# A change to a kernel

A Trainium2 kernel in raw Bass. Each change is traced through the code before it is run; then its result is given, and at the end why.

## The inputs

The reference program's inputs, by name, type and shape:

~~~text
x: float32 [1250, 512]
src: int32 [20000]
dst: int32 [20000]
edge_attr_8: float32 [20000, 8]
edge_type_2: int32 [20000]
edge_weight: float32 [20000]
L0_gnn_weight: float32 [512, 512]
L0_gnn_bias: float32 [512]
L1_gnn_basis1: float32 [30, 512, 512]
L1_gnn_att1: float32 [2, 30]
L1_gnn_gate_w1: float32 [2, 512, 1]
L1_gnn_root1: float32 [512, 512]
L1_gnn_bias1: float32 [512]
L1_gnn_basis2: float32 [30, 512, 512]
L1_gnn_att2: float32 [2, 30]
L1_gnn_gate_w2: float32 [2, 512, 1]
L1_gnn_root2: float32 [512, 512]
L1_gnn_bias2: float32 [512]
L2_gnn_W: float32 [512, 512]
L2_gnn_b: float32 [512]
L3_gnn_Wq: float32 [512, 512]
L3_gnn_bq: float32 [512]
L3_gnn_Wk: float32 [512, 512]
L3_gnn_bk: float32 [512]
L3_gnn_Wv: float32 [512, 512]
L3_gnn_bv: float32 [512]
L3_gnn_Wo: float32 [512, 512]
L3_gnn_bo: float32 [512]
~~~

## The kernel

This version passes the check below. Parts that the changes do not touch are left out, as marked.

~~~python
from contextlib import ExitStack
import concourse.bass as bass
from concourse import mybir
F32 = mybir.dt.float32
F16 = mybir.dt.float16
BF16 = mybir.dt.bfloat16
I32 = mybir.dt.int32
ALU = mybir.AluOpType
ACT = mybir.ActivationFunctionType
AX = mybir.AxisListType
P = 128
NODES = 1250
NT = -(-NODES // P)
NN = NT * P
D = 512
FT = D // P
EDGES = 20000
EC = 125
CH = EDGES // EC
# ... lines 20 to 26 left out
CW = 32
TT = NN // CW
MA = 4
MH = CW * MA
PIECES = [(0, 512), (512, 1024), (1024, NN)]
HOTS = 8
FIXED = 4
MORE = 2
BIG = 1e30
QUADS = 2
RB = 256
# ... lines 38 to 41 left out
REAL = [(0, 512), (512, 1024), (1024, NODES)]
MIXES = P // 4
BC = 8
GC = 2
# ... lines 46 to 54 left out
M0 = 8
def gnn_resnorm(nc, a, out):
    ctx = ExitStack()
    with ctx:
        def sb(name, shape, dt):
            return ctx.enter_context(nc.sbuf_tensor(name, shape, dt))
        def sem(name):
            return ctx.enter_context(nc.semaphore(name))
# ... lines 63 to 65 left out
        sup_d = dram("sup_d", (P, 2, NT, D), F16)
        w_d = [dram(f"w_d{i}", (RELS * FT, P, 2, D), F16) for i in range(2)]
        tab_d = dram("tab_d", (1, TT), I32)
        key_d = dram("key_d", (1, EDGES), F32)
        max_d = dram("max_d", (QUADS, NT * 4, P), F16)
# ... lines 71 to 73 left out
        R1 = sb("R1", [P, 2 * NT * NN], F16)
        R2 = sb("R2", [P, NT * NN], F32)
        R3 = sb("R3", [P, RELS * FT * NN], F32)
        W = sb("W", [P, 3, FT, D], F32)
        ident = sb("ident", [P, P], F32)
        ident16 = sb("ident16", [P, P], F16)
        ones = sb("ones", [P, P], F32)
        ones16 = sb("ones16", [P, P], F16)
        b16 = sb("b16", [P, 2, D], F16)
        attbd = sb("attbd", [P, 2, RELS, FT], F32)
        stat = sb("stat", [P, 16], F32)
        gw16 = sb("gw16", [P, 2, 2, FT, RELS], F16)
        gate = sb("gate", [P, NT, RELS], F32)
        qkb = sb("qkb", [DK, 2, HEADS], F32)
        w_b = W[:, :, :, :].rearrange("p a b c -> p (a b c)")
# ... lines 89 to 91 left out
        r3 = R3[:, :]
        CT = R1[:, :].rearrange("p (r k n) -> p r k n", r=2, k=NT)
        A16 = r2.bitcast(F16).rearrange("p (q k n) -> p q k n", q=2, k=NT)
        own = XX[:, :].bitcast(F16).rearrange("p (c m w) -> p c m w", c=CH, m=MA)
        hot = r3[:, 0:HOTS * NN // 2].bitcast(F16).rearrange("p (s r) -> p s r", s=HOTS)
        stage16 = r3[:, HOTS * NN // 2:HOTS * NN // 2 + 4 * NN // 2].bitcast(F16).rearrange("p (s r) -> p s r", s=4)
        assert HOTS * NN // 2 == NT * D and NT * D + FT * D <= RELS * FT * NN
        o = 0
        def in_w(n):
            nonlocal o
# ... lines 102 to 117 stand in the diff
            o += n
            assert o <= NT * NN
            return r1f[:, o - n:o]
        src_i = tmp(CH).bitcast(I32)
        dst_i = tmp(CH).bitcast(I32)
        typ_i = tmp(CH).bitcast(I32)
        wgt = tmp(CH)
        dcm_i = tmp(2 * EC).bitcast(I32).rearrange("p (g e) -> p g e", g=2)
        dcm = tmp(2 * EC).rearrange("p (g e) -> p g e", g=2)
        ext = tmp(4)
        diag4 = tmp(4 * HALF).rearrange("p (q c) -> p q c", q=4)
        crow = tmp(4 * HALF)
        ramp = tmp(CH)
        inside = tmp(CH)
        cond = tmp(CH)
        val = tmp(CH)
        bound = tmp(2)
        lohi = tmp(2)
        tabi = tmp(3).bitcast(I32)
        upper = tmp(TT)
        attin = tmp(2 * RELS)
        jmask = tmp(FT)
        jp = tmp(2)
        jpi = tmp(2).bitcast(I32)
        visits = tmp(1)
        rowf = tmp(CH)
        parts_i = tmp(CH).bitcast(I32)
        parts = tmp(CH)
        part_col = tmp(CH)
# ... lines 147 to 152 stand in the diff
            "p (g h q n) -> p g h q n", g=2, q=2, h=2)
        XTP = r3[:, 0:NT * D].rearrange("p (k f n) -> p k f n", k=NT, f=FT)
        W0P = r3[:, NT * D:NT * D + FT * D].rearrange("p (f n) -> p f n", f=FT)
        o = 0
        eq = r2[:, o:o + CH * CW // 2].bitcast(F16).rearrange("p (c w) -> p c w", c=CH)
        o += CH * CW // 2
        valA = r2[:, o:o + CH * MA // 2].bitcast(F16).rearrange("p (c m) -> p c m", m=MA)
        o += CH * MA // 2
        brow = r2[:, o:o + 2 * D].rearrange("p (a n) -> p a n", a=2)
        assert o + 2 * D <= NT * NN - 16 * D
        XT16 = XX[:, NT * D:].bitcast(F16).rearrange("p (q f n) -> p q f n", q=2, f=FT)
        W16 = w_b.bitcast(F16).rearrange("p (s q f n) -> p s q f n", s=3, q=2, f=FT)
        SUP = r3[:, 0:NT * D].bitcast(F16).rearrange("p (q k f) -> p q k f", q=2, k=NT)
        Z = r3.bitcast(F16).rearrange("p (r q k f) -> p r q k f", r=RELS, q=2, k=NT)
        def four(region, at):
            return region[:, at:at + 4 * D].rearrange("p (t n) -> p t n", t=4)
# ... lines 169 to 175 stand in the diff
        def BASIS(m):
            return BASIS_FIRST[m % 4] if m < M0 else BASIS_1[m % 4] if m < MIXES else BASIS_2[m % 2]
        def WST(m):
            return (wst_first if m < M0 else wst_1 if m < MIXES else wst_2)[:, m // 2 % 2, :, :, :]
        def whole(at):
# ... lines 181 to 186 left out
        bhl = r2[:, o:o + BC * HEADS].bitcast(F16).rearrange("p (c m) -> p c m", c=BC)
        o += BC * HEADS
        bramp = r2[:, o:o + GC * EC // 2].bitcast(F16)
        BM = r2[:, 0:GC * BC * EC // 2].bitcast(F16).rearrange("p (c e) -> p c e", c=BC)
        BMW = r2[:, GC * BC * EC // 2:GC * BC * EC].bitcast(F16).rearrange("p (c e) -> p c e", c=BC)
        BK = r2[:, FT * D:FT * D + 2 * BC * EC].rearrange("p (s n) -> p s n", s=2)
        o = FT * D
        def tmp2(n):
            nonlocal o
            o += n
            assert o <= 2 * FT * D
# ... lines 198 to 206 left out
        def kept(n):
            nonlocal o
            o += n
            assert o <= NT * NN
# ... lines 211 to 217 left out
        first = kept(BC)
# ... lines 219 to 230 left out
        def halves(region, slot, n):
            return region[0:n, slot * HEADS * NN // 2:(slot + 1) * HEADS * NN // 2].bitcast(F16).rearrange(
# ... lines 233 to 235 left out
        KHL = halves(r3, 0, P)
        KH = halves(r3, 1, DK + 1)
# ... lines 238 to 242 left out
        mxT = r1f[:, o1 + 160:o1 + 160 + P].bitcast(F16).rearrange("p (q n) -> p q n", q=QUADS)
# ... lines 244 to 248 left out
        assert o1 + QUADS * RB <= half
        nmask = r1f[:, half:2 * half].bitcast(BF16).rearrange("p (i n) -> p i n", i=NT)
        o2 = HEADS * NN
        junk = r2[:, o2:o2 + NN // 2].bitcast(F16)
        negative = r2[0:DK, o2 + NN // 2 + P:o2 + NN // 2 + P + DK // 2].bitcast(F16)
        yT = XT
        BW = 4 * RB
        BR = [w_b[:, 0:2 * BW], w_b[:, 2 * BW:4 * BW], r1f[:, half:half + 2 * BW]]
        ER = r1f[:, half + 2 * BW:half + 6 * BW].rearrange("p (s n) -> p s n", s=4)
        assert 6 * BW <= half
        NB = len(BR)
        Wo = W[:, 2, :, :]
        PS = ctx.enter_context(nc.psum_tensor("PS", [P, 8, 512], F32))
        def mm_out(b, n, m=P):
            return PS[0:m, b, 0:n]
# ... lines 264 to 273 left out
        zero_out = sem("zero_out")
        own_made = sem("own_made")
        hot_made = sem("hot_made")
        more_made = sem("more_made")
        more_used = sem("more_used")
# ... lines 279 to 288 stand in the diff
        jmask_made = sem("jmask_made")
        attbd_made = sem("attbd_made")
        minus_made = sem("minus_made")
        x_in = sem("x_in")
        xtp_in = [sem(f"xtp_in{i}") for i in range(2)]
# ... lines 294 to 303 left out
        wl_made = sem("wl_made")
# ... lines 305 to 387 left out
        def tile_ranges(eng, t4):
            ap = tab[:, bass.ds(t4 * 4, 4)]
            _, vals = nc.values_load_multi_w_load_instructions(ap, engines=(eng.engine,), min_val=0,
                                                                max_val=2 ** 31 - 1)
            ranges = []
            for p in vals:
                first = within((p >> 8) & 255, 0, CH - FIXED - 1)
                end = within(first + (p & 255) + FIXED, FIXED + 1, CH)
                ranges.append((first, end, eng.snap(p >> 16)))
            return ranges
        def flat(ap):
            return ap.rearrange("p a b -> p (a b)")
# ... lines 400 to 419 left out
        def TURNED(i):
            return PS[:, 2 * (i % 3):2 * (i % 3) + 2, :].rearrange("p a b -> p (a b)").bitcast(F16)
        def mixes_of(i):
            return range(min(M0 + 3 * i, MIXES), min(M0 + 3 * i + 3, MIXES))
        def MIXED(m):
            return 2 if m % 2 == 0 else 5 if m < M0 else 0 if m < MIXES else 1
        def bias_at(n):
            return b16[32 * (n % 4):32 * (n % 4) + 2, n // 4, :], ones16[32 * (n % 4):32 * (n % 4) + 2, :]
        def width(rb):
            return min(RB, NODES - rb * RB)
        @block.sync
        def _(sp):
# ... lines 432 to 442 left out
            for n, name in enumerate(BIASES):
                sp.dma_start(brow[32 * (n % 4):32 * (n % 4) + 2, n // 4, :],
                             a[name].rearrange("(u n) -> u n", u=1).broadcast_to([2, D])).then_inc(small_in, 16)
            def load_basis(m):
                layer, s = divmod(m, MIXES)
                landed = basis2_in[m % 2] if layer else basis_in[m % 4]
                sp.dma_start(BASIS(m).rearrange("p c n -> p (c n)"), a[f"basis{layer + 1}_s"][s]).then_inc(landed, 16)
            def mixed(m):
                ahead = 2 if m >= MIXES else 4
                if m % MIXES < MIXES - ahead:
                    sp.wait_ge(w_done, m + 1)
                    load_basis(m + ahead)
            sp.wait_ge(tab_out, 1)
            sp.dma_start(tab_d[0, :].rearrange("(t k) -> t k", k=1), tabi[0:TT, 0:1]).then_inc(tab_out, 16)
            sp.wait_ge(tab_out, 17)
            sp.dma_start(tab, tab_d).then_inc(tab_in, 16)
            for m in range(M0 - 4):
                mixed(m)
            for lo in (0, NT // 2):
                sp.wait_ge(sup_made, lo + NT // 2)
# ... lines 463 to 480 stand in the diff
                        sp.dma_start(W16[:, r, q, :, :],
                                     w_d[layer][FT * r:FT * (r + 1), :, q, :].rearrange("j p n -> p j n")).then_inc(
                                         w_in[layer], 16)
            def load_whole(n, name):
# ... lines 485 to 496 stand in the diff
            weights_in(0)
            sp.wait_ge(o_done, NT)
            load_whole(0, "root1")
            sp.dma_start(bdst_c[0:HALF, :, :], a["dst_c"].rearrange("(g c) e -> c g e", g=2)).then_inc(b_in, 16)
            sp.dma_start(bsrc_c[0:HALF, :, :], a["src_c"].rearrange("(g c) e -> c g e", g=2)).then_inc(b_in, 16)
# ... lines 502 to 504 left out
            for m in range(2):
                load_basis(MIXES + m)
# ... lines 507 to 516 left out
            for i in range(NT):
                sp.wait_ge(bm_made, i + 1)
                load_keys(i + 2)
                if i < 8:
                    for m in range(4):
                        mixed(MIXES + 4 * i + m)
            sp.wait_ge(w_stored, 64 * MIXES)
# ... lines 524 to 572 left out
        def _(pool):
# ... lines 574 to 578 left out
            pool.iota(jpi[:, 0:1], [[0, 1]], base=0, channel_multiplier=1).then_inc(const, 1)
            pool.memset(ident[:, :], 0.0).then_inc(const, 1)
            pool.memset(ident16[:, :], 0.0).then_inc(const, 1)
# ... lines 582 to 586 left out
            for m in (ident, ident16):
                pool.affine_select(out=m[:, :], in_=m[:, :], compare_op=ALU.not_equal, fill=1.0,
                                   base=0, pattern=[[-1, P]], channel_multiplier=1).then_inc(const, 1)
            pool.affine_select(out=upper, in_=upper, compare_op=ALU.is_ge, fill=0.0,
                               base=0, pattern=[[1, TT]], channel_multiplier=-1).then_inc(const, 1)
            pool.memset(zero, 0.0).then_inc(zero_made, 1)
            pool.wait_ge(zero_made, 1)
            def zeros(n):
                cells = bias_d[0:DUMP, :].rearrange("(n p s) h -> n p (s h)", n=ZF, p=P)
                if n < ZS:
                    pool.dma_start(cells[n].rearrange("p (a b) -> p a b", b=NN),
                                   zero.rearrange("p (u n) -> p u n", u=1).broadcast_to([P, 2, NN])).then_inc(
# ... lines 599 to 616 left out
            pool.iota(bramp, [[-1, GC * EC]], base=GC * EC, channel_multiplier=0,
                      allow_small_or_imprecise_dtypes=True).then_inc(bramp_made, 1)
            pool.wait_ge(zero_out, 16 * ZF)
            for b in range(BATCHES):
# ... lines 621 to 624 left out
                for c in range(b * BC, (b + 1) * BC):
                    if c and c % GC == 0:
                        pool.wait_ge(scattered, 16 * c)
                    pool.indirect_dma_start(bias_d, bass.IndirectOffsetOnAxis(ap=idx[0:EC, c:c + 1], axis=0),
                                            attr[0:EC, c, :], None, bounds_check=DUMP + GC * P - 1, oob_is_err=True,
                                            compute_op=ALU.add).then_inc(scattered, 16)
# ... lines 631 to 633 left out
        def _(dve):
            V = nc.vector
            chain = [0]
            def step(ins):
                chain[0] += 1
                ins.then_inc(vs, 1)
                dve.wait_ge(vs, chain[0])
# ... lines 641 to 646 stand in the diff
            V.memset(PS[:, 2, :], 0.0)
            V.memset(PS[:, 5, :], 0.0).then_inc(ps_zero, 1)
            dve.wait_ge(ends_in, 16)
            step(V.tensor_copy(dcm[0:HALF, :, :], dcm_i[0:HALF, :, :]))
            V.tensor_reduce(ext[0:HALF, 0:2], dcm[0:HALF, :, :], AX.X, ALU.min)
            step(V.tensor_reduce(ext[0:HALF, 2:4], dcm[0:HALF, :, :], AX.X, ALU.max))
# ... lines 653 to 655 left out
            step(V.tensor_scalar(flat(base[0:EC, :, :]), iota16[0:EC, 0:TT], float(NN), None, ALU.mult))
            V.tensor_scalar(bound[0:TT, 0:1], pidx[0:TT, :], float(CW), None, ALU.mult)
            step(V.tensor_scalar(bound[0:TT, 1:2], pidx[0:TT, :], float(CW), float(CW - 1), ALU.mult, ALU.add))
            step(V.tensor_scalar(ramp[0:TT, :], iota16[0:TT, 0:CH], -1.0, float(CH), ALU.mult, ALU.add))
            dve.wait_ge(ext_t, 1)
            step(V.tensor_copy(crow[0:TT, :], mm_out(0, 4 * HALF, TT)))
            step(V.tensor_scalar(inside[0:TT, :], crow[0:TT, 0:CH], bound[0:TT, 1:2], None, ALU.is_le))
            step(V.scalar_tensor_tensor(cond[0:TT, :], crow[0:TT, CH:2 * CH], bound[0:TT, 0:1], inside[0:TT, :],
                                        ALU.is_ge, ALU.mult))
            step(V.tensor_tensor(val[0:TT, :], cond[0:TT, :], ramp[0:TT, :], ALU.mult))
            step(V.tensor_reduce(lohi[0:TT, 0:1], val[0:TT, :], AX.X, ALU.max))
            step(V.tensor_scalar(lohi[0:TT, 0:1], lohi[0:TT, 0:1], -1.0, float(CH), ALU.mult, ALU.add))
            step(V.tensor_scalar(lohi[0:TT, 0:1], lohi[0:TT, 0:1], float(CH - FIXED - 1), None, ALU.min))
            step(V.tensor_scalar(ramp[0:TT, :], iota16[0:TT, 0:CH], 1.0, None, ALU.add))
            step(V.tensor_tensor(val[0:TT, :], cond[0:TT, :], ramp[0:TT, :], ALU.mult))
            step(V.tensor_reduce(lohi[0:TT, 1:2], val[0:TT, :], AX.X, ALU.max))
            step(V.scalar_tensor_tensor(lohi[0:TT, 1:2], lohi[0:TT, 0:1], float(FIXED + 1), lohi[0:TT, 1:2], ALU.add, ALU.max))
            V.scalar_tensor_tensor(visits[0:TT, :], lohi[0:TT, 1:2], -float(FIXED), lohi[0:TT, 0:1], ALU.add,
                                   ALU.subtract).then_inc(ready, 1)
# ... lines 675 to 677 left out
            step(V.tensor_scalar(parts_i[0:EC, :], part_col[0:EC, :], 1.0 / CW, None, ALU.mult))
            step(V.tensor_copy(parts[0:EC, :], parts_i[0:EC, :]))
            step(V.scalar_tensor_tensor(part_col[0:EC, :], parts[0:EC, :], -float(CW), part_col[0:EC, :], ALU.mult,
                                        ALU.add))
            for test, by in ((ALU.is_lt, -1.0), (ALU.is_ge, 1.0)):
                edge = 0.0 if by < 0 else float(CW)
                step(V.tensor_scalar(over[0:EC, :], part_col[0:EC, :], edge, by, test, ALU.mult))
                step(V.tensor_tensor(parts[0:EC, :], parts[0:EC, :], over[0:EC, :], ALU.add))
                step(V.scalar_tensor_tensor(part_col[0:EC, :], over[0:EC, :], -float(CW), part_col[0:EC, :], ALU.mult,
                                            ALU.add))
            step(V.scalar_tensor_tensor(key[0:EC, :], parts[0:EC, :], float(NN), rowf[0:EC, :], ALU.mult, ALU.add))
# ... lines 689 to 691 left out
            step(V.tensor_tensor(valA[0:EC, :, 2], wgt[0:EC, :], valA[0:EC, :, 3], ALU.subtract))
            dve.wait_ge(ext_t, 2)
            step(V.tensor_tensor(bound[0:TT, 0:1], PS[0:TT, 3, 0:1], lohi[0:TT, 1:2], ALU.subtract))
            step(V.tensor_scalar(bound[0:TT, 0:1], bound[0:TT, 0:1], float(CH), None, ALU.add))
            V.tensor_copy(tabi[0:TT, 0:1], bound[0:TT, 0:1])
            V.tensor_copy(tabi[0:TT, 1:2], lohi[0:TT, 0:1])
            step(V.tensor_copy(tabi[0:TT, 2:3], visits[0:TT, :]))
            for k in range(2):
                step(V.tensor_scalar(tabi[0:TT, 0:1], tabi[0:TT, 0:1], 8, None, ALU.logical_shift_left))
                step(V.tensor_tensor(tabi[0:TT, 0:1], tabi[0:TT, 0:1], tabi[0:TT, k + 1:k + 2], ALU.bitwise_or))
            V.tensor_copy(inside[0:TT, 0:1], visits[0:TT, :]).then_inc(tab_out, 1)
            step(V.tensor_tensor(eq[0:EC, :, :],
                                 part_col[0:EC, :].rearrange("p (c u) -> p c u", u=1).broadcast_to([EC, CH, CW]),
                                 iota16[0:EC, 0:CW].rearrange("p (u w) -> p u w", u=1).broadcast_to([EC, CH, CW]),
                                 ALU.is_equal))
            V.tensor_copy(rowf[0:EC, 0:1], rowf[0:EC, 0:1]).then_inc(ready, 1)
            V.tensor_tensor(own[0:EC, 0:CH, :, :],
                            eq[0:EC, 0:CH, :].rearrange("p c (u w) -> p c u w", u=1).broadcast_to(
                                [EC, CH, MA, CW]),
                            valA[0:EC, 0:CH, :].rearrange("p c (m u) -> p c m u", u=1).broadcast_to(
# ... lines 712 to 753 stand in the diff
            step(V.tensor_reduce(lowrow, ident[:, :].rearrange("p (g u) -> p g u", u=32)[:, :, 1], AX.X, ALU.add))
# ... lines 755 to 772 stand in the diff
                                PS[:, 6 + i % 2, :].rearrange("p (a b) -> p a b", a=FT),
                                XT16[:, 0, :, i * P:(i + 1) * P], ALU.subtract).then_inc(xt_made, 1)
            def mixed_low(m):
                h = m % 2
                dve.wait_ge(wh_made, m + 1)
                V.tensor_tensor(WST(m)[:, h, 1, :], mm_out(MIXED(m), D), WST(m)[:, h, 0, :],
                                ALU.subtract).then_inc(wl_made, 1)
            def split_low(n):
                src, slot = SPLITS[n]
                dve.wait_ge(w16h_made, n + 1)
                V.tensor_tensor(W16[:, slot, 1, :, :], src, W16[:, slot, 0, :, :], ALU.subtract).then_inc(w16_made, 1)
            def norm(s, i):
                dve.wait_ge(o_done, s * NT + i + 1)
                z = mm_out(4 + i % 2, D)
                x = X[:, i, :]
                if s == 3:
                    V.scalar_tensor_tensor(x, z, dis[:, i:i + 1], x, ALU.mult, ALU.add).then_inc(o_used, 1)
                else:
                    V.tensor_tensor(x, z, x, ALU.add).then_inc(o_used, 1)
# ... lines 792 to 796 left out
                V.tensor_scalar(x, x, mv[:, 0:1], rstd, ALU.subtract, ALU.mult).then_inc(x_made, 1)
                dve.wait_ge(x_made, NORMS[s] * NT + i + 1)
            def z_low(s, k):
                for r in range(ZRELS[s]):
# ... lines 801 to 803 left out
                    V.scalar_tensor_tensor(Z[:, r, 1, k, :], mm_out(zi % 2, D), scale, Z[:, r, 0, k, :], ALU.mult,
                                           ALU.subtract).then_inc(zl_made, 1)
            dve.wait_ge(x_in, 16)
            for i in range(NT):
                for m in mixes_of(i):
# ... lines 809 to 815 left out
            for k in range(1, NT):
                z_low(1, k)
                if k == 2:
# ... lines 819 to 821 left out
                    V.scalar_tensor_tensor(bdf[0:HALF, :, :], bdf[0:HALF, :, :], float(NN), bsf[0:HALF, :, :],
                                           ALU.mult, ALU.add).then_inc(keyc_made, 1)
                    V.tensor_copy(bkey[0:EC, :], bdst_t[0:EC, :])
                    step(V.tensor_copy(btf[0:EC, :], bsrc_t[0:EC, :]))
                    V.scalar_tensor_tensor(bkey[0:EC, :], bkey[0:EC, :], float(NN), btf[0:EC, :],
                                           ALU.mult, ALU.add).then_inc(bkey_made, 1)
# ... lines 828 to 840 left out
                if k == 7:
                    dve.wait_ge(bmb_done, 1)
                    V.tensor_tensor(attr[0:EC, :, :], attr[0:EC, :, :],
                                    PS[0:EC, 6, 0:HEADS].rearrange("p (u h) -> p u h", u=1).broadcast_to(
                                        [EC, CH, HEADS]), ALU.subtract).then_inc(bdiff_made, 1)
            def matched(b, lows=()):
# ... lines 847 to 851 left out
                four = [EC, BC // GC, GC, GC * EC]
# ... lines 853 to 868 left out
                V.scalar_tensor_tensor(bhl[0:EC, :, HEADS:], attr[0:EC, cs, :], BSCALE, bhl[0:EC, :, 0:HEADS],
                                       ALU.mult, ALU.subtract).then_inc(bhl_made, 1)
# ... lines 871 to 881 left out
            def summed_low(b):
                cs = slice(b * BC, (b + 1) * BC)
                dve.wait_ge(bsh_made, b + 1)
                V.tensor_tensor(attr[0:EC, cs, :],
                                PS[0:EC, 0, 0:16 * BC].rearrange("p (c m) -> p c m", c=BC)[:, :, HEADS:],
                                attr[0:EC, cs, :], ALU.add).then_inc(bsl_made, 1)
# ... lines 888 to 900 left out
            def summed_counts(i):
# ... lines 902 to 905 left out
                V.tensor_tensor(blk, blk, ident16[:, :], ALU.add).then_inc(csum_made, 1)
# ... lines 907 to 916 left out
            V.tensor_copy(degs, PS[:, 3, 32:32 + NT]).then_inc(deg_copied, 1)
# ... lines 918 to 927 left out
            V.tensor_scalar(negative, ident16[0:DK, 0:DK], -1.0, None, ALU.mult).then_inc(negative_made, 1)
            for i in range(NT):
                norm(3, i)
                blk = CT[:, 0, i, i * P:(i + 1) * P]
                V.tensor_tensor(blk, blk, ident16[:, :], ALU.subtract).then_inc(loops_out, 1)
# ... lines 933 to 938 left out
            def neighbours(i):
                dve.wait_ge(mt_done, i + 1)
                V.tensor_scalar(nmask[:, i, 0:NODES], TURNED(i)[:, 0:NODES], 0.0, -BIG, ALU.is_equal, ALU.mult).then_inc(
# ... lines 942 to 954 left out
            def max_turned(q):
                dve.wait_ge(mxt_done, q + 1)
                V.tensor_scalar(mxT[0:NT * 4, q, :], mm_out(BANK_OF("m", q), P, NT * 4), -1.0 / MSCALE, None, ALU.mult).then_inc(
# ... lines 958 to 986 left out
            def inverted(rb, q, half):
                lo, hi = half * RB // 2, min((half + 1) * RB // 2, width(rb))
                dve.wait_ge(den_read, rb + 1)
                V.reciprocal(rden[:, q, lo:hi], rden[:, q, lo:hi]).then_inc(rden_made, 1)
# ... lines 991 to 998 left out
            def residual(i):
                dve.wait_ge(p_done, i + 1)
                V.tensor_tensor(X[:, i, :], mm_out(7, D), X[:, i, :], ALU.add).then_inc(r_made, 1)
# ... lines 1002 to 1032 left out
        def _(act):
            S = nc.scalar
            for i in range(2):
                act.dma_start(attin[0:BJ, RELS * i:RELS * (i + 1)], a[f"att{i + 1}_r"]).then_inc(att_in, 16)
            for i in range(2):
                lo, hi = i * NT // 2, (i + 1) * NT // 2
                act.dma_start(XTP[:, lo:hi, :, :].rearrange("p k f n -> p (k f n)"),
                              a["xt"][:, lo * D:hi * D]).then_inc(xtp_in[i], 16)
# ... lines 1041 to 1044 left out
            for j in range(4):
                act.sem_inc(stored[j], 48)
            act.sem_inc(evicted, 2)
            act.wait_ge(jmask_made, 1)
            act.wait_ge(att_in, 32)
            for i in range(2 * RELS):
                ins = S.activation(attbd[0:BJ, i // RELS, i % RELS, :], jmask[0:BJ, :], ACT.Copy,
                                   scale=attin[0:BJ, i:i + 1])
            ins.then_inc(attbd_made, 1)
            def mix_stored(g):
                layer, s = 2 * g // MIXES, 2 * g % MIXES
                act.wait_ge(wl_made, 2 * g + 2)
                for c in range(4):
                    dst = w_d[layer].rearrange("j (s c) q n -> c j s q n", c=4)
                    act.dma_start(dst[c, :, s:s + 2, :, :],
                                  WST(2 * g)[32 * c:32 * c + RELS * FT, :, :, :]).then_inc(w_stored, 16)
            def first_high(i):
                act.wait_ge(sup_done, i + 1)
                S.activation(SUPS[:, 0, i, :], mm_out(6 + i % 2, D), ACT.Copy).then_inc(suph_made, 1)
            def first_low(i):
                act.wait_ge(sup_less, i + 1)
                S.activation(SUPS[:, 1, i, :], mm_out(6 + i % 2, D), ACT.Copy).then_inc(sup_made, 1)
            def first_mix_high(m):
# ... lines 1068 to 1070 left out
                S.activation(WST(m)[:, m % 2, 0, :], mm_out(MIXED(m), D), ACT.Copy).then_inc(wh_made, 1)
            def first_mix_low(m):
                act.wait_ge(w_less, m + 1)
                S.activation(WST(m)[:, m % 2, 1, :], mm_out(MIXED(m), D), ACT.Copy).then_inc(wl_made, 1)
                if m % 2:
                    mix_stored(m // 2)
            for i in range(NT + 1):
                if i < NT:
                    first_high(i)
                if i >= 1:
                    first_low(i - 1)
                if i >= 2:
                    if i - 2 < M0:
                        first_mix_high(i - 2)
                    if i >= 3:
# ... lines 1086 to 1116 stand in the diff
                             PS[:, 6 + i % 2, :].rearrange("p (a b) -> p a b", a=FT), ACT.Copy).then_inc(xth_made, 1)
            def mixed_high(m):
                g, h = m // 2, m % 2
                if h == 0 and m % MIXES >= 4:
                    act.wait_ge(w_stored, 64 * (g - 1))
                act.wait_ge(w_done, m + 1)
                S.activation(WST(m)[:, h, 0, :], mm_out(MIXED(m), D), ACT.Copy).then_inc(wh_made, 1)
                if h == 0 and m % MIXES and m != M0:
                    mix_stored(g - 1)
            def split_high(n):
# ... lines 1127 to 1130 left out
                elif n in (2, 3):
                    act.wait_ge(zz_done, Z0[3])
                elif n == 4:
                    act.wait_ge(o_done, 3 * NT)
                elif n == 5:
                    act.wait_ge(zz_done, Z0[3] + NT)
                S.activation(W16[:, slot, 0, :, :], src, ACT.Copy).then_inc(w16h_made, 1)
            def deviation(s, i):
                act.wait_ge(var_made, NORMS[s] * NT + i + 1)
                S.activation(std, mv[:, 1:2], ACT.Sqrt, bias=eps).then_inc(std_made, 1)
            def gates_opened(layer, lo, hi):
                act.wait_ge(gate_done, layer * NT + hi)
                if layer:
                    act.wait_ge(zl_made, Z0[2])
                S.activation(gate[:, lo:hi, :].rearrange("p a b -> p (a b)"), PS[:, 3, RELS * lo:RELS * hi],
                             ACT.Sigmoid).then_inc(gate_made, 1)
                act.wait_ge(gate_made, 2 * layer + 1 + (lo > 0))
            def z_high(s, k):
                for r in range(ZRELS[s]):
                    zi = Z0[s] + k * ZRELS[s] + r
                    act.wait_ge(zz_done, zi + 1)
                    scale = dis[:, k:k + 1] if s == 3 else gate[:, k, r:r + 1]
                    S.activation(Z[:, r, 0, k, :], mm_out(zi % 2, D), ACT.Copy, scale=scale).then_inc(zh_made, 1)
            for i in range(NT):
                for m in mixes_of(i):
# ... lines 1156 to 1163 stand in the diff
            transposed(1, NT - 1)
            z_high(1, 1)
            gates_opened(0, ZBATCH, NT)
            for k in range(2, NT):
                z_high(1, k)
                if k == 5:
                    split_high(0)
                if k == 7:
                    act.wait_ge(bdiff_made, 1)
                    S.activation(attr[0:EC, :, :], attr[0:EC, :, :], ACT.Exp).then_inc(bexp_made, 1)
            def hidden(i):
# ... lines 1175 to 1177 left out
                S.activation(HT, mm_out(4 + i % 2, D), ACT.Relu).then_inc(h_made, 1)
            def summed_high(b):
                act.wait_ge(bsum_done, b + 1)
                S.activation(attr[0:EC, b * BC:(b + 1) * BC, :],
                             PS[0:EC, 0, 0:16 * BC].rearrange("p (c m) -> p c m", c=BC)[:, :, 0:HEADS],
                             ACT.Copy).then_inc(bsh_made, 1)
            for i in range(NT):
                if i < 8:
                    for m in range(4):
                        mixed_high(MIXES + 4 * i + m)
                    if i == 7:
                        mix_stored(MIXES - 1)
# ... lines 1190 to 1211 left out
            S.activation(dis, degs, ACT.Sqrt).then_inc(dis_sqrt, 1)
# ... lines 1213 to 1227 left out
            def high_part(g):
                o_, which, p_ = g // 6, g // 3 % 2, g % 3
                lo, hi = PIECES[p_]
# ... lines 1231 to 1237 left out
            def low_part(g):
                o_, which, p_ = g // 6, g // 3 % 2, g % 3
                lo, hi = PIECES[p_]
# ... lines 1241 to 1247 left out
            def value(i):
                act.wait_ge(v_done, i + 1)
                S.activation(VA[:, i, :, :].rearrange("p h e -> p (h e)"), mm_out(BANK_OF("v", i), D),
                             ACT.Copy).then_inc(v_made, 1)
# ... lines 1252 to 1270 left out
            def y_kept(rb, q):
# ... lines 1272 to 1274 left out
                S.activation(yT[:, 2 * q:2 * q + 2, rb * RB:rb * RB + w],
                             PS[:, 4 + q, :].rearrange("p (e r) -> p e r", e=2)[:, :, 0:w], ACT.Copy).then_inc(y_read, 1)
# ... lines 1277 to 1289 left out
            def deviations(k, lo, hi):
                act.wait_ge(stats_made, hi)
                S.activation(rstds[:, lo:hi], mvs[:, lo:hi, 1], ACT.Sqrt, bias=eps).then_inc(std4_made, 1)
# ... lines 1293 to 1295 left out
        def _(pe):
            T = nc.tensor
# ... lines 1298 to 1301 left out
            def mix(m):
                layer = m // MIXES
                if layer:
                    pe.wait_ge(basis2_in[m % 2], 16 * ((m - MIXES) // 2 + 1))
                else:
                    pe.wait_ge(basis_in[m % 4], 16 * (m // 4 + 1))
                if m >= 2:
                    pe.wait_ge(wl_made, m - 1)
                for c in range(4):
                    ins = T.matmul(PS[32 * c:32 * c + RELS * FT, MIXED(m), :],
                                   attbd[0:BJ, layer, :, :].rearrange("p r j -> p (r j)"),
                                   BASIS(m)[0:BJ, c, :], start=True, stop=True, skip_group_check=True)
                ins.then_inc(w_done, 1)
            def first_mix_less(m):
                pe.wait_ge(wh_made, m + 1)
                T.matmul(mm_out(MIXED(m), D), minus16[:, :], WST(m)[:, m % 2, 0, :], start=False, stop=True,
                         skip_group_check=True).then_inc(w_less, 1)
            def first_support(i):
# ... lines 1320 to 1323 left out
                for f in range(FT):
                    ins = T.matmul(mm_out(6 + i % 2, D), XTP[:, i, f, :], W0P[:, f, :], start=f == 0, stop=f == FT - 1)
                ins.then_inc(sup_done, 1)
            def first_less(i):
                pe.wait_ge(suph_made, i + 1)
                T.matmul(mm_out(6 + i % 2, D), minus16[:, :], SUPS[:, 0, i, :], start=False, stop=True,
                         skip_group_check=True).then_inc(sup_less, 1)
            pe.wait_ge(w0_in, 16)
            pe.wait_ge(minus_made, 1)
            for i in range(NT + 1):
                if i < NT:
                    first_support(i)
                if i == 1:
                    pe.wait_ge(ready, 2)
                    T.matmul(mm_out(3, 1, TT), upper[0:TT, :], visits[0:TT, :], start=True, stop=True).then_inc(ext_t, 1)
# ... lines 1339 to 1343 left out
                if i >= 2:
                    if i - 2 < M0:
                        mix(i - 2)
                    if i >= 3:
                        first_mix_less(i - 3)
            pe.wait_ge(wl_made, M0)
# ... lines 1350 to 1359 stand in the diff
                    return ins
                def fixed(m):
                    pe.wait_ge(hot_made, t4 * 16 + (FIXED * j + m + 1))
                    return visit(lo + m, lambda p0, p1: hot[0:EC, FIXED * (j % 2) + m, p0:p1], m == 0)
                pe.wait_ge(evicted, t4 * 4 + (j + 1))
                fixed(0)
                with pe.Fori(lo + FIXED, hi) as c:
                    v = c + off
# ... lines 1368 to 1382 stand in the diff
                else:
                    pe.wait_ge(x_made, {1: 0, 3: 1, 4: 2}[n] * NT + i + 1)
                if (n - 1) * NT + i >= 2:
                    pe.wait_ge(xt_made, (n - 1) * NT + i - 1)
                for f in range(FT):
                    src = HT[:, f * P:(f + 1) * P] if n == 2 else X[:, i, f * P:(f + 1) * P]
                    ins = T.transpose(PS[:, 6 + i % 2, f * P:(f + 1) * P], src, ident[:, :])
                ins.then_inc(xt_done, 1)
            def gates(layer, i):
# ... lines 1392 to 1396 left out
                for n, (p, q) in enumerate(THREE):
                    for f in range(FT):
                        ins = T.matmul(PS[:, 3, RELS * i:RELS * (i + 1)], XT16[:, p, f, i * P:(i + 1) * P],
                                       gw16[:, q, layer, f, :], start=n == 0 and f == 0, stop=n == 2 and f == FT - 1)
                ins.then_inc(gate_done, 1)
            def z_tile(s, k):
                pe.wait_ge(xt_made, (s - 1) * NT + k + 1)
                for r in range(ZRELS[s]):
# ... lines 1405 to 1412 left out
                    for n, (lhs, rhs) in enumerate(terms):
                        ins = T.matmul(mm_out(zi % 2, D), lhs, rhs, start=n == 0, stop=n == len(terms) - 1)
                    ins.then_inc(zz_done, 1)
            def out_tile(s, i, mixes=()):
# ... lines 1417 to 1424 left out
                if s == 0:
                    terms = [(A16[:, p, k, rows], SUP[:, q, k, :]) for p, q in THREE for k in range(NT)]
                    terms.append((one, bias))
                elif s == 3:
                    terms = [(CT[:, 0, k, rows], Z[:, 0, q, k, :]) for k in range(NT) for q in range(2)]
                else:
                    terms = [(XT16[:, p, f, rows], W16[:, 2, q, f, :]) for p, q in THREE for f in range(FT)]
                    terms.append((one, bias))
                    terms += [(CT[:, r, k, rows], Z[:, r, q, k, :]) for k in range(NT) for r in range(RELS)
                              for q in range(2)]
                every = len(terms) // (len(mixes) + 1)
                for n, (lhs, rhs) in enumerate(terms):
                    ins = T.matmul(mm_out(4 + i % 2, D), lhs, rhs, start=n == 0, stop=n == len(terms) - 1)
                    if mixes and n % every == every - 1 and n < len(terms) - 1:
                        mix(mixes.pop(0))
# ... lines 1440 to 1446 stand in the diff
                out_tile(0, i, mixes_of(i))
                if i >= 2:
                    turn(1, i - 2)
                if i >= 3:
                    gates(0, i - 3)
# ... lines 1452 to 1459 left out
            for k in range(2, NT):
                z_tile(1, k)
                if k == 4:
                    pe.wait_ge(bmax_made, 1)
                    T.transpose(mm_out(7, EC, HEADS), bmax[0:EC, :], ident[0:EC, 0:EC]).then_inc(bmt_done, 1)
                if k == 6:
                    pe.wait_ge(bdiag_made, 1)
                    T.matmul(mm_out(6, HEADS, EC), ones[0:HEADS, 0:EC], diag8[0:HEADS, :], start=True,
                             stop=True).then_inc(bmb_done, 1)
            def summed(b):
# ... lines 1470 to 1472 left out
                for c in range(BC):
                    for i in range(GC):
                        ins = T.matmul(PS[0:EC, 0, 16 * c:16 * c + 16],
# ... lines 1476 to 1480 left out
            for i in range(NT):
                if i < 2:
                    pe.wait_ge(zl_made, Z0[2])
                out_tile(1, i, [MIXES + 4 * i + m for m in range(4)] if i < 8 else [])
# ... lines 1485 to 1544 left out
            def queries_keys(g):
                o_, which, p_ = g // 6, g // 3 % 2, g % 3
                lo, hi = PIECES[p_]
# ... lines 1548 to 1553 left out
            def less_high(g):
                o_, which, p_ = g // 6, g // 3 % 2, g % 3
                lo, hi = PIECES[p_]
                pe.wait_ge(qkh_made, g + 1)
                for e in range(2):
                    ins = T.matmul(PS[DK * e:DK * (e + 1), BANK_OF("q", g), 0:hi - lo], negative,
                                   (QHH, KHL)[which][0:DK, 2 * o_ + e, lo:hi], start=False, stop=True,
                                   skip_group_check=True)
                ins.then_inc(ql_done, 1)
            def values(i):
# ... lines 1564 to 1570 left out
                T.matmul(mm_out(bank, D), one, bias, start=False, stop=True).then_inc(v_done, 1)
# ... lines 1572 to 1585 left out
            def max_turned(q):
                turn_free("m", q)
                pe.wait_ge(mxk_made, q + 1)
                T.transpose(mm_out(BANK_OF("m", q), P, NT * 4), mxk[:, q, :], ident[:, :]).then_inc(mxt_done, 1)
# ... lines 1590 to 1662 left out
            def projected(i):
# ... lines 1664 to 1669 left out
                T.matmul(mm_out(7, D), one, bias, start=False, stop=True).then_inc(p_done, 1)
# ... lines 1671 to 1731 left out
~~~

## The check

Each version is built for the chip and then run in the instruction-level simulator with its race detector on. The run must end, and the outputs must be finite and agree with the reference within bounds. A version can fail by a data race, a semaphore race, a deadlock, NaN or inf, wrong values, a read of memory that it has not written, or a refusal by the build. The simulator fills memory that was never written with NaN and refuses most reads of bytes that still belong to an earlier tile. The race detector takes semaphore waits and drains, with what follows from them, as order. Queue order serves between TensorE's matmuls and transposes, except in the row-tile case below; on another engine it does not order a compute instruction's write after an earlier compute instruction's read, whatever the distance. It also counts as data races, when nothing orders them, two engines on one PSUM bank and 32-partition quadrant, reads included; two matmuls from different row tiles of one tiling mode into one bank and quadrant; and two Pool instructions in which different Q7 cores both read or both write the same 16 partitions, the cores being counted from each operand's start partition. A wait on an engine's compute instruction covers its earlier compute instructions. Most reads of SBUF or PSUM bytes last written under another tensor's name are refused, padding included.

## Change 1, to the kernel above

~~~diff
--- before.py
+++ after.py
@@ -102,16 +102,14 @@
             o += n
             assert o <= 3 * FT * D
             return w_b[:, o - n:o]
-        ah = [in_w(NN) for b in range(2)]
-        al = [in_w(NN // 2).bitcast(F16) for b in range(2)]
-        key = in_w(CH)
+        o = 8 * D
         base = in_w(TT).rearrange("p (t u) -> p t u", u=4)
         iota16 = in_w(NN // 2).bitcast(F16)
         tab = in_w(TT)[0:1, :].bitcast(I32)
-        assert o >= 2 * FT * D
-        zero = in_w(NN)
+        fix16 = in_w(P // 2).bitcast(F16)
+        zero = r3[:, NT * D + 2 * NN + CH:NT * D + 3 * NN + CH]
         more = zero.bitcast(F16).rearrange("p (s r) -> p s r", s=MORE)
-        minus16 = in_w(P // 2).bitcast(F16)
+        key = r3[:, NT * D + 2 * NN:NT * D + 2 * NN + CH]
         o = 0
         def tmp(n):
             nonlocal o
@@ -147,6 +145,7 @@
         over = tmp(CH)
         gw = tmp(2 * FT * RELS).rearrange("p (i f r) -> p i f r", i=2, f=FT)
         lowrow = tmp(1)
+        minus16 = tmp(P // 2).bitcast(F16)
         assert o <= 6 * NN // 2 + NN // 4
         SUPS = r1f[:, NT * NN - NT * D:NT * NN].bitcast(F16).rearrange("p (q k f) -> p q k f", q=2, k=NT)
         wst_first = r1f[:, NT * NN // 2 - 4 * D:NT * NN // 2].bitcast(F16).rearrange(
@@ -169,7 +168,7 @@
         def staged(region, at):
             return region[:, at:at + 4 * D].bitcast(F16).rearrange("p (g h q n) -> p g h q n", g=2, q=2, h=2)
         BASIS_FIRST = [four(r2, NT * NN - (4 - n) * 4 * D) for n in range(4)]
-        BASIS_1 = [four(r3, NT * D), four(r3, NT * D + 4 * D), four(w_b, 0), four(w_b, 4 * D)]
+        BASIS_1 = [four(w_b, 0), four(w_b, 4 * D), four(r3, NT * D), four(r3, NT * D + 4 * D)]
         BASIS_2 = [four(r2, 8 * D), four(r2, 12 * D)]
         wst_1 = staged(w_b, 8 * D)
         wst_2 = staged(r2, 16 * D)
@@ -279,10 +278,10 @@
         built = sem("built")
         evicted = sem("evicted")
         stored = [sem(f"stored{j}") for j in range(4)]
-        a_built = sem("a_built")
-        asum_made = sem("asum_made")
-        a0h_made = sem("a0h_made")
-        a0_made = sem("a0_made")
+        copied = sem("copied")
+        fixed_up = sem("fixed_up")
+        fix_made = sem("fix_made")
+        pad_zero = sem("pad_zero")
         ends_in = sem("ends_in")
         att_in = sem("att_in")
         small_in = sem("small_in")
@@ -463,18 +462,19 @@
                 sp.dma_start(sup_d[:, :, lo:lo + NT // 2, :], SUPS[:, :, lo:lo + NT // 2, :]).then_inc(sup_out, 16)
             for t in range(TT):
                 k, j = divmod(t, 4)
-                if j == 0 and k >= 2:
-                    sp.wait_ge(a0_made, k - 1)
                 if t == 8:
                     sp.wait_ge(sup_out, 32)
                     sp.wait_ge(b16_made, 1)
                 if t == 24:
                     sp.wait_ge(w_stored, 64 * M0 // 2)
-                sp.wait_ge(evicted, t + 3)
+                if t == 32:
+                    for m in range(M0, M0 + 2):
+                        load_basis(m)
+                sp.wait_ge(copied, t + 1)
+                sp.dma_start(A16[32 * j:32 * j + 32, 0, k, :], stage16[96:128, j, :]).then_inc(stored[j], 16)
                 for r in range(RELS):
-                    sp.dma_start(CT[32 * j:32 * j + 32, r, k, :], stage16[32 * r:32 * r + 32, j, 0:NN]).then_inc(
+                    sp.dma_start(CT[32 * j:32 * j + 32, r, k, :], stage16[32 * r:32 * r + 32, j, :]).then_inc(
                         stored[j], 16)
-                sp.dma_start(al[k % 2][32 * j:32 * j + 32, :], stage16[64:96, j, 0:NN]).then_inc(stored[j], 16)
             def weights_in(layer):
                 for r in range(RELS):
                     for q in range(2):
@@ -485,12 +485,10 @@
                 sp.dma_start(SPLITS[n][0].rearrange("p t n -> p (t n)"), a[name]).then_inc(late_in[n], 16)
             for j in range(4):
                 sp.wait_ge(stored[j], 48 * (NT + 1))
-            for m in range(M0, M0 + 2):
+            sp.wait_ge(fixed_up, TT)
+            for m in range(M0 + 2, M0 + 4):
                 load_basis(m)
             sp.dma_start(X.rearrange("p k f -> p (k f)"), a["x"]).then_inc(x_in, 16)
-            sp.wait_ge(a0_made, NT)
-            for m in range(M0 + 2, M0 + 4):
-                load_basis(m)
             for m in range(M0, MIXES):
                 mixed(m)
             sp.wait_ge(w_stored, 64 * MIXES // 2)
@@ -641,6 +639,8 @@
             dve.sem_inc(more_made, CH)
             dve.wait_ge(const, CONST)
             V.tensor_scalar(minus16, ident16[:, :], -1.0, None, ALU.mult).then_inc(minus_made, 1)
+            V.memset(fix16[:, 0:96], 0.0)
+            V.tensor_tensor(fix16[:, 96:128], ident16[:, 64:96], ident16[:, 96:128], ALU.subtract).then_inc(fix_made, 1)
             step(V.tensor_scalar(jpi[:, 1:2], jpi[:, 0:1], FT - 1, None, ALU.bitwise_and))
             step(V.tensor_copy(jp[:, 0:1], jpi[:, 1:2]))
             V.tensor_scalar(jmask, iota16[:, 0:FT], jp[:, 0:1], None, ALU.is_equal).then_inc(jmask_made, 1)
@@ -712,42 +712,31 @@
                                 [EC, CH, MA, CW]), ALU.mult).then_inc(own_made, 1)
             dve.wait_ge(zero_out, 16 * ZS)
             dve.wait_ge(sup_done, NT)
+            dve.wait_ge(wl_made, M0)
+            V.memset(PS[:, 2, NODES - 2 * D:NN - 2 * D], 0.0)
+            V.memset(PS[:, 5, NODES - 2 * D:NN - 2 * D], 0.0).then_inc(pad_zero, 1)
             dve.wait_ge(tab_in, 16)
             def make(rng, t4, j):
                 lo, hi, off = rng
                 def fixed(m):
-                    V.tensor_scalar(hot[0:EC, FIXED * (j % 2) + m, :], iota16[0:EC, :], base[0:EC, bass.ds(t4, 1), j],
+                    V.tensor_scalar(hot[0:EC, FIXED * (j % 2) + m, 0:NODES], iota16[0:EC, 0:NODES], base[0:EC, bass.ds(t4, 1), j],
                                     key[0:EC, bass.ds(lo + m, 1)], ALU.add, ALU.is_equal).then_inc(hot_made, 1)
                 dve.wait_ge(built, t4 * 4 + (j + 1))
                 fixed(0)
                 with dve.Fori(lo + FIXED, hi) as c:
                     v = c + off
                     dve.wait_ge(more_used, v + 1)
-                    V.tensor_scalar(flat(more[0:EC, bass.ds(v & (MORE - 1), 1), :]), iota16[0:EC, :],
+                    V.tensor_scalar(flat(more[0:EC, bass.ds(v & (MORE - 1), 1), 0:NODES]), iota16[0:EC, 0:NODES],
                                     base[0:EC, bass.ds(t4, 1), j], key[0:EC, bass.ds(c, 1)], ALU.add,
                                     ALU.is_equal).then_inc(more_made, 1)
                 for m in range(1, FIXED):
                     fixed(m)
-            def asum(k, b):
+            def windows(t4):
+                rngs = tile_ranges(dve, t4)
                 for j in range(4):
-                    dve.wait_ge(stored[j], (k + 2) * 48)
-                V.tensor_tensor(ah[b], ah[b], al[b], ALU.add).then_inc(asum_made, 1)
-            def a0_low(k, b):
-                dve.wait_ge(a0h_made, k + 1)
-                V.tensor_tensor(flat(A16[:, 1, bass.ds(k, 1), :]), ah[b], flat(A16[:, 0, bass.ds(k, 1), :]),
-                                ALU.subtract).then_inc(a0_made, 1)
-            def windows(t4, lag, b):
-                rngs = tile_ranges(dve, t4)
-                make(rngs[0], t4, 0)
-                if lag > 1:
-                    a0_low(t4 - 2, b)
-                make(rngs[1], t4, 1)
-                make(rngs[2], t4, 2)
-                make(rngs[3], t4, 3)
-                if lag > 0:
-                    asum(t4 - 1, 1 - b)
+                    make(rngs[j], t4, j)
             with dve.Fori(0, 1) as t4:
-                windows(t4, 0, 0)
+                windows(t4)
             dve.wait_ge(small_in, 16 * SMALL_LOADS)
             step(V.tensor_copy(gw16[:, 0, :, :, :], gw))
             V.tensor_tensor(gw16[:, 1, :, :, :], gw, gw16[:, 0, :, :, :], ALU.subtract)
@@ -755,18 +744,8 @@
             step(V.tensor_scalar(lowrow, lowrow, -1.0, None, ALU.mult))
             step(V.tensor_copy(b16[:, :, :], brow))
             V.scalar_tensor_tensor(b16[:, :, :], b16[:, :, :], lowrow, brow, ALU.mult, ALU.add).then_inc(b16_made, 1)
-            with dve.Fori(1, 2) as t4:
-                windows(t4, 1, 1)
-            with dve.Fori(1, NT // 2) as t:
-                for e in range(2):
-                    windows(t * 2 + e, 2, e)
-            dve.wait_ge(a0h_made, NT - 1)
-            V.tensor_tensor(A16[:, 1, NT - 2, :], ah[0], A16[:, 0, NT - 2, :], ALU.subtract).then_inc(a0_made, 1)
-            for j in range(4):
-                dve.wait_ge(stored[j], 48 * (NT + 1))
-            V.tensor_tensor(ah[1], ah[1], al[1], ALU.add).then_inc(asum_made, 1)
-            dve.wait_ge(a0h_made, NT)
-            V.tensor_tensor(A16[:, 1, NT - 1, :], ah[1], A16[:, 0, NT - 1, :], ALU.subtract).then_inc(a0_made, 1)
+            with dve.Fori(1, NT) as t4:
+                windows(t4)
             def turned_low(n, i):
                 dve.wait_ge(xth_made, (n - 1) * NT + i + 1)
                 V.tensor_tensor(XT16[:, 1, :, i * P:(i + 1) * P],
@@ -1086,31 +1065,19 @@
                         first_mix_low(i - 3)
             assert M0 == NT - 2
             act.wait_ge(tab_in, 16)
-            def a0_high(k, b):
-                act.wait_ge(asum_made, k + 1)
-                S.activation(flat(A16[:, 0, bass.ds(k, 1), :]), ah[b], ACT.Copy).then_inc(a0h_made, 1)
-            def group(t4, b=None, again=True):
+            act.wait_ge(pad_zero, 1)
+            with act.Fori(0, NT) as t4:
                 for j in range(4):
                     act.wait_ge(built, t4 * 4 + (j + 3))
                     act.wait_ge(stored[j], t4 * 48 + 48)
-                    if j == 0 and again:
-                        act.wait_ge(a0_made, t4 - 1)
                     banks = PS[:, 3 * (j % 2):3 * (j % 2) + 3, :].rearrange("p a b -> p (a b)")
-                    S.activation(stage16[0:96, j, 0:NN], banks[0:96, 0:NN], ACT.Copy)
-                    S.activation(ah[0 if b is None else 1 - b][32 * j:32 * j + 32, :], banks[96:128, 0:NN],
+                    S.activation(stage16[:, j, :], banks[:, 0:NN], ACT.Copy).then_inc(copied, 1)
+                    act.wait_ge(fixed_up, t4 * 4 + (j + 1))
+                    S.activation(flat(A16[32 * j:32 * j + 32, 1, bass.ds(t4, 1), :]), banks[96:128, 0:NN],
                                  ACT.Copy).then_inc(evicted, 1)
-                    if j == 2 and b is not None:
-                        a0_high(t4 - 1, b)
-            group(0, None, False)
-            group(1, 0, False)
-            with act.Fori(1, NT // 2) as t:
-                for e in range(2):
-                    group(t * 2 + e, 1 - e)
             act.wait_ge(sup_out, 32)
             for q in range(2):
                 act.dma_start(SUP[:, q, :, :], sup_d[:, q, :, :]).then_inc(sup_in[q], 16)
-            act.wait_ge(asum_made, NT)
-            S.activation(A16[:, 0, NT - 1, :], ah[1], ACT.Copy).then_inc(a0h_made, 1)
             def transposed(n, i):
                 act.wait_ge(xt_done, (n - 1) * NT + i + 1)
                 S.activation(XT16[:, 0, :, i * P:(i + 1) * P],
@@ -1156,8 +1123,9 @@
                     mixed_high(m)
                 if i >= 2:
                     transposed(1, i - 2)
+                if MIXES - 1 in mixes_of(i):
+                    mix_stored(MIXES // 2 - 1)
                 deviation(0, i)
-            mix_stored(MIXES // 2 - 1)
             transposed(1, NT - 2)
             gates_opened(0, 0, ZBATCH)
             z_high(1, 0)
@@ -1350,10 +1318,16 @@
             pe.sem_inc(more_used, CH + MORE)
             pe.sem_inc(built, 2)
             pe.wait_ge(tab_in, 16)
-            def build(rng, j, t4):
+            def fix(t4, j):
+                pe.wait_ge(copied, t4 * 4 + (j + 1))
+                for b, (p0, p1) in enumerate(REAL):
+                    ins = T.matmul(mm_out(3 * (j % 2) + b, p1 - p0), fix16[:, :], stage16[:, j, p0:p1], start=False,
+                                   stop=True, skip_group_check=True)
+                ins.then_inc(fixed_up, 1)
+            def build(rng, j, t4, first):
                 lo, hi, off = rng
                 def visit(c, hots, first):
-                    for b, (p0, p1) in enumerate(PIECES):
+                    for b, (p0, p1) in enumerate(REAL):
                         ins = T.matmul(mm_out(3 * (j % 2) + b, p1 - p0),
                                        own[0:EC, bass.ds(c, 1), :, :].rearrange("p c m w -> p (c m w)"),
                                        hots(p0, p1), start=first, stop=True, skip_group_check=True)
@@ -1368,15 +1342,21 @@
                     pe.wait_ge(more_made, v + 1)
                     visit(c, lambda p0, p1: flat(more[0:EC, bass.ds(v & (MORE - 1), 1), p0:p1]),
                           False).then_inc(more_used, 1)
+                if j:
+                    fix(t4, j - 1)
+                elif not first:
+                    fix(t4 - 1, 3)
                 for m in range(1, FIXED):
                     ins = fixed(m)
                 ins.then_inc(built, 1)
             pe.wait_ge(own_made, 1)
-            with pe.Fori(0, NT) as t4:
-                rngs = tile_ranges(pe, t4)
-                for j in range(4):
-                    build(rngs[j], j, t4)
-            pe.sem_inc(a_built, 1)
+            pe.wait_ge(fix_made, 1)
+            for lo, hi in ((0, 1), (1, NT)):
+                with pe.Fori(lo, hi) as t4:
+                    rngs = tile_ranges(pe, t4)
+                    for j in range(4):
+                        build(rngs[j], j, t4, lo == 0)
+            fix(NT - 1, 3)
             def turn(n, i):
                 if n == 2:
                     pe.wait_ge(h_made, i + 1)
@@ -1440,7 +1420,8 @@
                 ins.then_inc(o_done, 1)
             pe.wait_ge(evicted, TT + 2)
             pe.wait_ge(b16_made, 1)
-            pe.wait_ge(a0_made, NT)
+            for j in range(4):
+                pe.wait_ge(stored[j], 48 * (NT + 1))
             pe.wait_ge(sup_in[0], 16)
             pe.wait_ge(sup_in[1], 16)
             for i in range(NT):
~~~

### Trace

1. The hunks, in order.
 - `in_w` now starts at `o = 8 * D`; `ah`/`al` go, `fix16` comes, and `zero`, `more` and `key` move to R3.
 - `minus16` moves to the R1 temporaries.
 - `BASIS_1` swaps its W and R3 pairs.
 - `a_built`, `asum_made`, `a0h_made`, `a0_made` go; `copied`, `fixed_up`, `fix_made`, `pad_zero` come.
 - Sync stores stage rows 96:128 into `A16[..0,k]`, waits on `copied`, and loads bases 8 and 9 at t=32 and 10 and 11 after `fixed_up`.
 - Vector builds `fix16`, zeroes the pads of banks 2 and 5, and makes only `0:NODES`.
 - Scalar copies all 128 rows, waits on `fixed_up`, then writes `A16[..1]`; `mix_stored(15)` moves into the loop.
 - TensorE uses REAL pieces, adds `fix`, and waits on `stored` in place of `a0_made`.

2. Space. P=128, NN=1280, D=512, TT=40, CH=160. W has 6144 words; `in_w` uses 4096+40+640+40+64=4880. R3 has RELS*FT*NN=10240 words (48 per window is three DMAs, so RELS=2). There hot is 0:5120, stage16 5120:7680, `key` 7680:7840, `zero` 7840:9120. XTP is 0:5120 and W0P 5120:7168, so neither touches `key` or `zero`. The temporaries stay under the asserted 4160; `minus16` sits near word 3301, taking HALF as 80. Everything fits.

3. Is `minus16` overwritten while in use? Its words lie in CT k=5, r=0, stored at t=20. Its printed readers, `first_less` and `first_mix_less`, precede the builds on TensorE, and that store waits on `copied`, which follows `built`. `gw` and `lowrow` are there too; `if t == 8: ... sp.wait_ge(b16_made, 1)` covers them. Ordered.

4. A16 is now written from t=0, straight into R2. Which old data is there? `eq` is 0:2560, `valA` 2560:2880, `brow` 2880:3904, BASIS_FIRST 4608:12800.
 - `A16[:,0,0]` is 0:640. Vector's last read of `eq` is the product that signals `own_made`; TensorE waits on it, then `built`, `copied` and the store follow.
 - `brow` is reached at k=4, t=16, after the `b16_made` wait at t=8.
 - `A16[:,1,0]` is 6400:7040, inside BASIS_FIRST. TensorE has `pe.wait_ge(wl_made, M0)` before any build, so mixes 0..7 have finished reading, and sync's loop over `range(M0 - 4)` loads nothing past basis 7 there.
 No access is left unordered among the printed ones.

5. Pads. REAL's last piece is 1024:1250, so bank 2 or 5 gets columns 0:226. Scalar reads 0:1280, so columns 226:256 matter. Vector memsets `NODES - 2 * D:NN - 2 * D` = 226:256 on all partitions. A later `start=True` clears only written-bits, as the Trainium skill's PSUM page says, not data, so the zeros stay for all 40 windows.
 Could the memset meet another engine on those banks? Mixes 0..7 use banks 2 and 5; Vector waits `wl_made, M0`, which is Scalar's last read. TensorE's first build waits `hot_made` 1, which Vector issues after the memsets, and a wait on a compute instruction covers its engine's earlier compute instructions. Scalar waits `pad_zero`. No bank conflict follows.

6. Does that wait on `wl_made` close a cycle? Bases 4..7 need sync's `mixed(0..3)`, which needs `tab_out`, raised by Vector earlier in its order. TensorE's mixes need `minus_made`, also earlier. Scalar's `first_mix_low` loop runs before it waits on `tab_in`. Vector is released.

7. The window pipeline, with t=4*t4+j.
 - t=0: `hot_made` 1 and `evicted` 1 (starts at 2) let build 0 run. `built` becomes 3; Scalar needs 3, and `stored[0]` 48 is preset. Scalar copies, `copied`=1, then waits `fixed_up` 1.
 - Build 1 needs `evicted` 2, so it runs fixed(0) and its loop, then fix(0,0) waits `copied` 1, writes banks 0..2, `fixed_up`=1. Scalar evicts, `evicted`=3.
 - Build 2 needs `evicted` 3, so banks 0..2 are free.
 - t=4: `elif not first: fix(t4 - 1, 3)` waits copied 0*4+4=4, on banks 3..5, while build 4 uses 0..2.
 - t=39: the trailing `fix(NT - 1, 3)` waits `copied` 40 and gives `fixed_up` 40; `evicted` ends at 42=TT+2.
 Vector's make(t) waits `built` t+1, that is window t-2 built, so hot slots j%2 are free; `more` keeps its order fixed(0), loop, fixed(1..3) on both sides. No cycle.

8. Stage slot reuse. Window t+4 is copied into slot j after `stored[j]` 48*(t4+1)+48, that is all three DMAs of the earlier use; only those three are in flight on that semaphore. TensorE's read of the slot was covered by Scalar's earlier `fixed_up` wait. The final 48*(NT+1)=528 equals 48+480.

9. Does `fix` compute the right thing? Column 96+i of `fix16` has +1 at row 64+i and -1 at row 96+i; columns 0:96 are zeroed before `fix_made`. So row 96+i becomes sum_high + f16(sum_low) - f16(sum_high), and `A16[..0]` already holds f16(sum_high). `valA` column 2 is `wgt` minus column 3, so the pair sums to the weight. `start=False` accumulates because the window's own matmuls set the bits in those columns. Stage columns read stop at 1250 and are finite. Operands are fp16 in SBUF with N at most 512, which is legal; the eviction from rows 96:128 to 32j:32j+32 starts on quadrants.

10. Bases. Bases 8 and 9 go to W 0:4096 at t=32, where no printed line now keeps anything; `iota16`, `base`, `tab` and `fix16` lie above, under `wst_1`, whose first write (mix 8, after `w_done` 9) follows all builds and fixes. Bases 10 and 11 go to R3 5120:9216 after all `stored` and `fixed_up` TT, so stage, `key` and `more` are dead. TensorE asks `basis_in` 48 for m=8; 16*(8//4+1)=48, the third load on that semaphore. X is loaded over `own` after the same waits. SUP over hot follows Scalar's last `fixed_up` wait.

11. `mix_stored(15)` now runs at i=7, since `mixes_of(7)` is 29,30,31. It waits `wl_made` 32 from Vector's `mixed_low`, whose source `wh_made` 32 Scalar has just raised. Vector's mix loop heads its i=7 body; lines 809 to 815 are left out, but what it needs from `deviation(0, 7)` is printed inside `norm`, naturally after. Sync's `w_stored` 64*16 is still met.

12. Removed semaphores: every printed wait on `a0_made`, `asum_made` and `a0h_made` goes with its increments. `a_built` has no printed wait; the left-out lines are not judged.

13. Weighing: no fault emerged. The riskiest new access is the Scalar read of bank columns never written by a matmul, closed by the memset with `act.wait_ge(pad_zero, 1)`; next is the second pass over a window's banks, closed by `copied`, `fixed_up` and `evicted`. The version is forecast to pass.

Verdict before the run: it passes the check (chance of passing: 83 in 100).

### Result

The version passed the check.

## Why change 1 passed

A near version failed with a data race:

~~~text
RaceCondition: Single-core race (core 0)
WRITE(R3) without proper synchronization with prior op READ(R3) which is PE instruction #822, but this WRITE is only synchronized with PE instructions through #821. The current op is SDMA packets on HWDGE queue of SP (qSPDynamicHW) engines 0,1,2,3,4,5,6,7,8,9,10,11,12,13,14,15 (#145 on engine 0).
Prior Instruction I-6347 :  PE Matmult wait:S[copied]>=40 out=[dt.float32@PS_set+394752:[[4096, 32], [1, 512]]] in=[dt.float16@R3_set+1324800:[[20480, 64], [1, 512]], dt.float16@W_set+796064:[[12288, 64], [1, 32]]] start_tensor_calc=False stop_tensor_calc=True tile_size=(64, 32) tile_position=(64, 96) 
[cut]
~~~

From that version to this one:

~~~diff
--- before.py
+++ after.py
@@ -107,6 +107,6 @@
         iota16 = in_w(NN // 2).bitcast(F16)
         tab = in_w(TT)[0:1, :].bitcast(I32)
-        fix16 = in_w(CW // 2).bitcast(F16)
-        zero = in_w(NN)
+        fix16 = in_w(P // 2).bitcast(F16)
+        zero = r3[:, NT * D + 2 * NN + CH:NT * D + 3 * NN + CH]
         more = zero.bitcast(F16).rearrange("p (s r) -> p s r", s=MORE)
         key = r3[:, NT * D + 2 * NN:NT * D + 2 * NN + CH]
@@ -486,4 +486,5 @@
             for j in range(4):
                 sp.wait_ge(stored[j], 48 * (NT + 1))
+            sp.wait_ge(fixed_up, TT)
             for m in range(M0 + 2, M0 + 4):
                 load_basis(m)
@@ -639,6 +640,6 @@
             dve.wait_ge(const, CONST)
             V.tensor_scalar(minus16, ident16[:, :], -1.0, None, ALU.mult).then_inc(minus_made, 1)
-            V.tensor_tensor(fix16[64:128, :], ident16[64:128, 64:96], ident16[64:128, 96:128],
-                            ALU.subtract).then_inc(fix_made, 1)
+            V.memset(fix16[:, 0:96], 0.0)
+            V.tensor_tensor(fix16[:, 96:128], ident16[:, 64:96], ident16[:, 96:128], ALU.subtract).then_inc(fix_made, 1)
             step(V.tensor_scalar(jpi[:, 1:2], jpi[:, 0:1], FT - 1, None, ALU.bitwise_and))
             step(V.tensor_copy(jp[:, 0:1], jpi[:, 1:2]))
@@ -1321,6 +1322,6 @@
                 pe.wait_ge(copied, t4 * 4 + (j + 1))
                 for b, (p0, p1) in enumerate(REAL):
-                    ins = T.matmul(PS[96:128, 3 * (j % 2) + b, 0:p1 - p0], fix16[64:128, :],
-                                   stage16[64:128, j, p0:p1], start=False, stop=True, skip_group_check=True)
+                    ins = T.matmul(mm_out(3 * (j % 2) + b, p1 - p0), fix16[:, :], stage16[:, j, p0:p1], start=False,
+                                   stop=True, skip_group_check=True)
                 ins.then_inc(fixed_up, 1)
             def build(rng, j, t4, first):
~~~

The place that could most easily have broken is the tail of the window loop. `fix(NT - 1, 3)` reads `stage16[:, 3, ...]`, R3 words 7040:7665 (columns 0:1250 of slot 3), and only waits for `copied` 40. The last stores wait for that same count, so `stored[j]` reaching 528 says nothing about this matmul. `load_basis(10)` then writes R3 5120:7168 and `load_basis(11)` 7168:9216, over the same words. `sp.wait_ge(fixed_up, TT)` keeps it right: each of the 40 fixes increments `fixed_up` once, on its last matmul.

The near version lacked that wait. Its message names the prior read, PE #822, waiting `S[copied]>=40`, at R3_set+1324800: 64 rows of 20480 plus 14080 fp16 elements, which is word 7040, the first piece of slot 3. There `fix` read `stage16[64:128, j, p0:p1]`; here it reads all rows, but the words are the same. The write is an SP DMA, likely basis 10, as the message does not name it.

The rule comes from the check: only semaphore waits and drains, with what follows from them, order a DMA write after another engine's read. In the kernel before the change the printed readers of `stage16` were DMAs counted by `stored`, and no printed matmul read it.

On a chip. No chip run of this version is shown, and a pass in the simulator leaves that open.

The trace in hindsight. The forecast was right. Step 10 decided it: bases 10 and 11 reach R3 "after all `stored` and `fixed_up` TT", the wait the near version lacked. It only asserts this; it does not show that `stored` alone would miss the last `fix`.

Step 13 is false in "never written by a matmul": mixes 0..7 wrote all 512 columns of banks 2 and 5, and `first_mix_less` wrote them on all 128 partitions. The memset replaces those values in the pad columns 226:256. Step 13 also ranks this access above the R3 reload.

Step 11 is also wrong that what Vector needs from `deviation(0, 7)` is printed inside `norm`: no wait on `std_made` is printed there, and lines 792 to 796 are left out. Step 11 rested partly on left-out lines 809 to 815, and step 10's "X is loaded over `own`" on a definition not printed. The pass settles both doubts for the simulator only.

To carry over. When a change gives a staging buffer a new reader on another engine, check that whatever next overwrites the buffer is ordered after that reader, by a semaphore wait or a drain or what follows from them, above all for the last trip; a wait on the older readers' DMAs does not cover it when those DMAs were issued without waiting for it.
